# Cross, causal self and cross attention layers, then an MLP

A Trainium2 kernel in Tile, and a series of changes to it. Each change is traced through the code, then its result is given.

The kernel runs 48 attention items, three layers for each of sixteen sequences, in the sequence given by `ORDER`, and then eight MLP groups of two sequences each. For an item, TensorE forms score blocks in PSUM, ScalarE takes their exponential into `pt` tiles, and a second set of matmuls multiplies these by `va`, whose 32 columns per head carry 16 head values and a column that yields the softmax sum. The result is copied to `av_sb`; DMAs through the DRAM tile `hop` regroup the head values into `oT` and the sums into `sums`, and the reciprocals come back through `inv_hop` as `inv`. Two `va` buffers alternate between items, and Tile derives all semaphores from the reads and writes of each tile. The sums and their reciprocals are also accumulated in `seen`, and a branch at the end recomputes with `shifted_layers` if any grew too large.

## The inputs

The reference program's inputs, by name, type and shape:

~~~text
x: float32 [16, 256, 256]
ctx_1024: float32 [16, 256, 256]
mask_BxS2_bf1: bool [16, 256]
L0_xattn_Wq: float32 [256, 256]
L0_xattn_Wk: float32 [256, 256]
L0_xattn_Wv: float32 [256, 256]
L0_xattn_Wo: float32 [256, 256]
L0_xattn_g_q: float32 [256]
L0_xattn_g_c: float32 [256]
L0_xattn_g_out: float32 [256]
L1_xattn_ln1_g: float32 [256]
L1_xattn_ln1_b: float32 [256]
L1_xattn_sa_wq: float32 [256, 256]
L1_xattn_sa_bq: float32 [256]
L1_xattn_sa_wk: float32 [256, 256]
L1_xattn_sa_bk: float32 [256]
L1_xattn_sa_wv: float32 [256, 256]
L1_xattn_sa_bv: float32 [256]
L1_xattn_sa_wo: float32 [256, 256]
L1_xattn_sa_bo: float32 [256]
L1_xattn_ln2_g: float32 [256]
L1_xattn_ln2_b: float32 [256]
L1_xattn_ca_wq: float32 [256, 256]
L1_xattn_ca_bq: float32 [256]
L1_xattn_ca_wk: float32 [256, 256]
L1_xattn_ca_bk: float32 [256]
L1_xattn_ca_wv: float32 [256, 256]
L1_xattn_ca_bv: float32 [256]
L1_xattn_ca_wo: float32 [256, 256]
L1_xattn_ca_bo: float32 [256]
L1_xattn_ln3_g: float32 [256]
L1_xattn_ln3_b: float32 [256]
L1_xattn_fc1_w: float32 [256, 1024]
L1_xattn_fc1_b: float32 [1024]
L1_xattn_fc2_w: float32 [1024, 256]
L1_xattn_fc2_b: float32 [256]
~~~

## The kernel

This version passes the check below. Parts that the changes do not touch are left out, as marked.

~~~python
from contextlib import ExitStack
import concourse.bass as bass
import concourse.tile as tile
from concourse import mybir
from concourse.masks import make_identity
from concourse._compat import with_exitstack
F32 = mybir.dt.float32
U8 = mybir.dt.uint8
I32 = mybir.dt.int32
AF = mybir.ActivationFunctionType
ALU = mybir.AluOpType
AX = mybir.AxisListType
P = 128
B, S, D = 16, 256, 256
H, HD = 16, 16
FF = 1024
NC = S // P
KC = D // P
NT = H // 4
SCALE = HD ** -0.5
EPS_RMS = 1e-6
EPS_LN = 1e-5
BIG = 2.0 ** 66
SUM_HIGH = 1e20
N_ATT = 3 * B
ORDER = [int(n) for n in "000001010102210210210121021012210101021212122222"]
Y_LIVE = 8
PT_LIVE = 6
HT_LIVE = 3
# ... lines 30 to 32 left out
NVEC = 32
(R_SAV, R_CAV, R_SAO, R_CAO, R_FC2, R_GOUT) = range(0, 6 * D, D)
NROW = 6 * D
SWAP = [(i // HD) * HD + (i + HD // 2) % HD for i in range(32)]
def attended(j):
    b = ORDER[:j].count(ORDER[j])
    return b, [i for i in range(N_ATT) if ORDER[i] == ORDER[j] - 1][b] if ORDER[j] else None
def turned_ahead():
    slots = {}
    def place(j, tried):
        for m in range(j - 3, max(attended(j)[1] + 2, j - 8), -1):
            if ORDER[m] != 1 and m not in tried:
                tried.add(m)
                if m not in slots or place(slots[m], tried):
                    slots[m] = j
                    return True
        return False
# ... lines 50 to 75 left out
):
    nc = tc.nc
    const = ctx.enter_context(tc.tile_pool(name="const", bufs=1))
    small = ctx.enter_context(tc.tile_pool(name="small", bufs=4))
    work = tc.alloc_tile_pool(name="work", bufs=2)
    def ctile(shape, name, dtype=F32):
        return const.tile(shape, dtype, tag=name, name=name)
# ... lines 83 to 85 left out
    def rows_of(b):
        return cur[:, NC * b : NC * b + NC, :]
# ... lines 88 to 90 left out
    def batch(b):
        xTs[b] = work.tile([P, KC, S], F32, tag="xT", name=f"xT{b}", bufs=3)
        yTs[b] = work.tile([P, KC, S], F32, tag="yT", name=f"yT{b}", bufs=Y_LIVE)
        ys[b] = work.tile([P, NC, D], F32, tag="y", name=f"y{b}", bufs=3)
        return [
            (rows_of(b), x[b].rearrange("(c p) d -> p c d", p=P)),
            (ys[b], y[b].rearrange("(c p) d -> p c d", p=P)),
            (xTs[b], xt[b].rearrange("(k p) s -> p k s", p=P)),
            (yTs[b], yt[b].rearrange("(k p) s -> p k s", p=P)),
        ]
    def load(b, order=(0, 1, 2, 3)):
        pieces = batch(b)
        for n in order:
            nc.sync.dma_start(out=pieces[n][0], in_=pieces[n][1])
    def load_w(t, aps, eng):
        at = 0
        for a in aps:
            m = a.shape[1]
            eng.dma_start(out=t[:, :, at : at + m], in_=a.rearrange("(k p) n -> p k n", p=P))
            at += m
# ... lines 111 to 132 left out
    dram = ctx.enter_context(tc.tile_pool(name="dram", bufs=2, space=bass.MemoryType.DRAM))
    vas = [ctile([P, NC, H, 32], f"va_{i}") for i in range(2)]
    psS = tc.alloc_tile_pool(name="psS", bufs=2, space=bass.MemoryType.PSUM)
    psA = tc.alloc_tile_pool(name="psA", bufs=1, space=bass.MemoryType.PSUM)
    psD = tc.alloc_tile_pool(name="psD", bufs=3, space=bass.MemoryType.PSUM)
    def dense_ps():
        return psD.tile([P, 512], F32, tag="d", name="d")
# ... lines 140 to 144 left out
    zeros = work.tile([P, 512], F32, tag="inv", name="zeros")
# ... lines 146 to 148 left out
    def fold_bias(items):
        ps = dense_ps()
        for k in range(KC):
            for j, (t, at, vcol) in enumerate(items):
                nc.tensor.matmul(
                    ps[32 * j : 32 * j + 32, :D],
                    lhsT=vec[:, vcol + k : vcol + k + 1].to_broadcast([P, 32]),
                    rhs=t[:, k, at : at + D],
                    start=(k == 0), stop=(k == KC - 1), skip_group_check=True,
                )
        sb = work.tile([P, 2 * D], F32, tag="a", name="fold")
        nc.scalar.copy(sb[:, :D], ps[:, :D])
        hop = dram.tile([4, D], F32, tag="fold", name="fold_hop")
        nc.sync.dma_start(out=hop, in_=sb[0:P:32, :D])
        return hop
    def fold_back(hop):
        cols = small.tile([P, 4, KC], F32, tag="cols", name="cols")
        nc.sync.dma_start(
            out=cols.rearrange("p j t -> p (j t)"),
            in_=hop.rearrange("j (m p) -> p (j m)", p=P),
        )
        return cols
    qk_cols = vec[:, V_QK : V_QK + 8].rearrange("p (n t) -> p n t", t=KC)
    def fold_att(cols, row_v):
        for n, j in ((0, 0), (1, 1), (2, 3)):
            nc.vector.tensor_tensor(qk_bias[:, n], cols[:, j], qk_cols[:, n], ALU.add)
        nc.vector.tensor_copy(qk_bias[:, 3], qk_cols[:, 3])
        row = bias_sb[:, R_SAV : R_SAV + D]
        nc.vector.tensor_tensor(row, row_v, row, ALU.add)
    def fold_fc1(cols):
        nc.vector.tensor_tensor(
            fb1.rearrange("p (j t) -> p j t", t=KC), cols,
            vec[:, V_FC1B : V_FC1B + FF // P].rearrange("p (j t) -> p j t", t=KC), ALU.add,
        )
    def fold_gain(w, cols, vcol, chunks=range(KC), eng=nc.vector):
        for k in chunks:
            eng.tensor_scalar(
                w[:, k, cols], w[:, k, cols], vec[:, vcol + k : vcol + k + 1], None, ALU.mult
            )
    def inv_sqrt(src, eps, tag, r=None):
        if r is None:
            r = small.tile([P, NC], F32, tag=f"r_{tag}", name=f"r_{tag}")
        nc.gpsimd.tensor_scalar(r, src, eps, None, ALU.add)
        nc.gpsimd.tensor_tensor(r, r, nhalf, ALU.pow)
        return r
    def mean_squares(src, tag):
        ms = small.tile([P, NC], F32, tag=f"ms_{tag}", name=f"ms_{tag}")
        for c in range(NC):
            sq = work.tile([P, D], F32, tag="sq", name="sq", bufs=1)
            nc.vector.scalar_tensor_tensor(
                sq, src[:, c, :], 1.0 / D, src[:, c, :], ALU.mult, ALU.mult,
                accum_out=ms[:, c : c + 1],
            )
        return ms
    def ln_stats(src):
        st = small.tile([P, NC, 6], F32, tag="bst", name="bst")
        mv = small.tile([P, NC, 2], F32, tag="bmv", name="bmv")
        for c in range(NC):
            nc.vector.bn_stats(st[:, c, :], src[:, c, :])
            nc.vector.bn_aggr(mv[:, c, :], st[:, c, :])
        return mv, inv_sqrt(mv[:, :, 1], EPS_LN, "ln")
    def ln_apply(src, mv, r, pool):
        xn = pool.tile([P, NC, D], F32, tag="xn", name="xn")
        for c in range(NC):
            nc.vector.tensor_scalar(
                xn[:, c, :], src[:, c, :], mv[:, c, 0:1], r[:, c : c + 1],
                ALU.subtract, ALU.mult,
            )
        return xn
    def turn_tile():
        return work.tile([P, 4, KC, NC, 32], F32, tag="hT", name="hT", bufs=HT_LIVE)
    def turn_ps(src):
        ps = dense_ps()
        for c in range(NC):
            for k in range(KC):
                nc.tensor.transpose(
                    ps[:, k * S + c * P : k * S + (c + 1) * P],
                    src[:, c, k * P : (k + 1) * P], ident,
                )
        return ps
    def turned(src):
        ps = turn_ps(src)
        t = turn_tile()
        nc.scalar.copy(
            t.rearrange("p q k c i -> p (k c) q i"),
            ps.rearrange("p (k q i) -> p k q i", q=4, i=32),
        )
        return t
    def pieces_out(xn):
        t = work.tile([P, 4, KC, NC, 32], F32, tag="a", name="turn")
        for k in range(KC):
            nc.vector.transpose(
                t[:, :, k].rearrange("p g c i -> p c g i"),
                xn[:, :, k * P : (k + 1) * P].rearrange("p c (g j) -> p c g j", j=32),
            )
        hop = dram.tile([P, 4, KC * NC * 32], F32, tag="turn", name="turn_hop")
        nc.sync.dma_start(out=hop, in_=t.rearrange("p g k c i -> p g (k c i)"))
        return hop
    def pieces_in(t, hop):
        for g in range(4):
            nc.sync.dma_start(
                out=t[32 * g : 32 * g + 32].rearrange("p q k c i -> p q (k c i)"),
                in_=hop.rearrange("(q j) g f -> g j q f", j=32)[g],
            )
    def by_groups(t):
        return t.rearrange("p (c q i) -> p c q i", c=NC, i=32)
    def all_tokens(src, k, like=None):
        if len(src.shape) == 3:
            return src[:, k], like
        if like is not None:
            like = by_groups(like)
        return src[:, :, k].rearrange("p q c i -> p c q i"), like
    def some_tokens(src, k, c, j):
        if len(src.shape) == 3:
            return src[:, k, c * P + j : c * P + j + 32]
        return src[:, j // 32, k, c, :]
    def add_bias(t, row):
        nc.gpsimd.tensor_tensor(
            t, t, bias_sb[:, row : row + D].unsqueeze(1).to_broadcast([P, NC, D]), ALU.add
        )
    def by_feature(src, w, at, ts=range(KC)):
        ps = dense_ps()
        for t in ts:
            for k in range(KC):
                for j in range(0, P, 32):
                    tokens, o = all_tokens(src, k, ps[j : j + 32, t * S : (t + 1) * S])
                    nc.tensor.matmul(
                        o, lhsT=w[:, k, at + t * P + j : at + t * P + j + 32], rhs=tokens,
                        start=(k == 0), stop=(k == KC - 1), skip_group_check=True,
                    )
        return ps.rearrange("p (t s) -> p t s", s=S)
    def by_token(src, w, at):
        ps = dense_ps()
        for c in range(NC):
            for k in range(KC):
                for j in range(0, P, 32):
                    nc.tensor.matmul(
                        ps[j : j + 32, c * D : (c + 1) * D],
                        lhsT=some_tokens(src, k, c, j), rhs=w[:, k, at : at + D],
                        start=(k == 0), stop=(k == KC - 1), skip_group_check=True,
                    )
        return ps.rearrange("p (c d) -> p c d", d=D)
    class Att:
        def __init__(self, i):
# ... lines 293 to 298 left out
            self.x = rows_of(self.b)
            self.va = vas[i % 2]
            if self.causal:
                self.blocks = [[(0, 0)], [(0, 1), (1, 1)], [(1, 0)]]
                self.parts = [[(0, 0)], [(0, 1)], [(1, 1), (1, 0)]]
            else:
                self.blocks = [[(t, kc)] for t in range(KC) for kc in range(NC)]
                self.parts = self.blocks
            self.pts = {}
        def stats_x(self):
            self.pad = pads[self.b % 2]
            self.rx = self.pad[0][:, :NC]
            inv_sqrt(mean_squares(self.x, "x"), EPS_RMS, "x", self.rx)
        def stats_y(self):
            self.ry = inv_sqrt(mean_squares(ys.pop(self.b), "y"), EPS_RMS, "y")
            self.sy = small.tile([P, NC], F32, tag="sy", name="sy")
            nc.gpsimd.tensor_scalar(self.sy, self.ry, SCALE, 1.0, ALU.mult, ALU.mult)
        def stats(self):
            if self.layer == 0:
                self.stats_x()
                self.stats_y()
            else:
                self.mv, self.r = ln_stats(self.x)
        def spread(self):
            self.rq = work.tile([P, S], F32, tag="rq", name="rq")
            ps = psA.tile([P, 2, S], F32, tag="A", name="A").rearrange("p i s -> p (i s)")
            for c in range(NC):
                for j in range(0, P, 32):
                    nc.tensor.matmul(
                        ps[j : j + 32, c * P : (c + 1) * P],
                        lhsT=self.rx[:, c : c + 1].to_broadcast([P, 32]), rhs=ident,
                        start=True, stop=True, skip_group_check=True,
                    )
            nc.scalar.copy(self.rq, ps[:, :S])
        def send(self):
            if self.layer == 0 and self.i > 1:
                nc.vector.transpose(self.pad[1], self.pad[0])
                self.rq_hop = dram.tile([S], F32, tag="rq", name="rq_hop")
                for c in range(NC):
                    nc.sync.dma_start(
                        out=self.rq_hop[c * P : (c + 1) * P].rearrange("(g j) -> g j", j=32),
                        in_=self.pad[1][c:P:32],
                    )
        def receive(self):
            if self.layer == 0 and self.i > 1:
                self.rq = work.tile([P, S], F32, tag="rq", name="rq")
                nc.sync.dma_start(out=self.rq, in_=self.rq_hop.partition_broadcast(P))
        def norm(self):
            if self.layer > 0:
                self.xn = ln_apply(self.x, self.mv, self.r, work)
        def keep(self):
            if self.layer > 0:
                add_bias(self.x, R_SAO if self.layer == 1 else R_CAO)
        def turn(self):
            if self.layer == 0:
                self.hT = xTs.pop(self.b)
            else:
                self.hT = turned(self.xn)
            self.kvT = self.hT if self.layer == 1 else yTs[self.b]
        def pieces_out(self):
            self.norm()
            self.hop = pieces_out(self.xn)
        def pieces_in(self):
            self.hT = turn_tile()
            pieces_in(self.hT, self.hop)
            self.kvT = self.hT if self.layer == 1 else yTs[self.b]
        def rotated(self, ps, n):
            bias = qk_bias[:, 2 * (self.layer - 1) + n, :]
            a = work.tile([P, KC, S], F32, tag="a", name="a")
# ... lines 368 to 371 left out
            u = work.tile([P, KC, S], F32, tag="u", name="u", bufs=1)
# ... lines 373 to 375 left out
            for t, table in ((a, cos_t), (u, sin_t)):
                nc.vector.tensor_tensor(
                    t, t, table.unsqueeze(1).to_broadcast([P, KC, S]), ALU.mult
                )
            return a, u
        def q(self, both=True):
            ps = by_feature(self.hT, self.w, 0)
            self.qm = work.tile([P, KC, 2, S], F32, tag="qm", name="qm", bufs=2)
            if self.layer == 0:
                rq = self.rq.unsqueeze(1).to_broadcast([P, KC, S])
                for i in range(2):
                    nc.vector.scalar_tensor_tensor(
                        self.qm[:, :, i, :], ps, parity[i], rq, ALU.mult, ALU.mult
                    )
                return
            a, u = self.rotated(ps, 0)
            nc.vector.tensor_tensor(a, a, u, ALU.add)
            nc.vector.tensor_scalar(self.qm[:, :, 0, :], a, parity[0], None, ALU.mult)
            self.rotated_q = a
            if both:
                nc.vector.tensor_scalar(self.qm[:, :, 1, :], a, parity[1], None, ALU.mult)
        def second_mask(self):
            if self.layer > 0:
                nc.scalar.activation(
                    self.qm[:, :, 1, :], self.rotated_q, AF.Copy, scale=parity[1]
                )
        def first_qk(self):
            self.qm = work.tile([P, KC, 2, S], F32, tag="qm", name="qm", bufs=2)
            self.kT = work.tile([P, KC, S], F32, tag="kT", name="kT", bufs=2)
            ps = by_feature(self.hT, self.w, 0)
            self.spread()
            for t in range(KC):
                nc.scalar.copy(self.kT[:, t], by_feature(self.kvT, self.w, D, [t])[:, t])
            self.stats_y()
            for t in range(KC):
                for i in range(2):
                    nc.vector.scalar_tensor_tensor(
                        self.qm[:, t, i, :], ps[:, t], parity[i], self.rq, ALU.mult, ALU.mult
                    )
        def k(self):
            ps = by_feature(self.kvT, self.w, D)
            self.kT = work.tile([P, KC, S], F32, tag="kT", name="kT", bufs=2)
            if self.layer > 0:
                a, u = self.rotated(ps, 1)
                nc.vector.tensor_tensor(self.kT, a, u, ALU.add)
            else:
                nc.scalar.copy(self.kT, ps)
        def v(self):
            ps = by_token(self.kvT, self.w, 2 * D)
            va = self.va
            if self.layer == 0:
                m2 = slice(NC * self.b, NC * self.b + NC)
                nc.gpsimd.tensor_copy(
                    va[:, :, :, 16], mask01[:, m2].unsqueeze(2).to_broadcast([P, NC, H])
                )
                for c in range(NC):
                    nc.vector.tensor_scalar(
                        va[:, c, :, 0:HD], ps[:, c, :].rearrange("p (h d) -> p h d", d=HD),
                        self.ry[:, c : c + 1],
                        mask01[:, NC * self.b + c : NC * self.b + c + 1], ALU.mult, ALU.mult,
                    )
            else:
                row = R_SAV if self.layer == 1 else R_CAV
                nc.gpsimd.memset(va[:, :, :, 16], 1.0)
                nc.vector.tensor_tensor(
                    va[:, :, :, 0:HD], ps.rearrange("p c (h d) -> p c h d", d=HD),
                    bias_sb[:, row : row + D].rearrange("p (h d) -> p h d", d=HD)
                    .unsqueeze(1).to_broadcast([P, NC, H, HD]),
                    ALU.add,
                )
        def scores(self, n):
            units = self.blocks[n]
            kc = units[0][1]
            q0 = kc * P if self.causal else 0
            m = S - q0
            w = 2 * m * len(units)
            pss = [psS.tile([P, 2, 512], F32, tag="S", name="S") for g in range(2)]
            for u, (t, _) in enumerate(units):
                for g, ps in enumerate(pss):
                    for j in range(2):
                        r = slice(32 * (2 * g + j), 32 * (2 * g + j) + 32)
                        nc.tensor.matmul(
                            ps[:, j, 2 * m * u : 2 * m * (u + 1)]
                            .rearrange("p (i s) -> p i s", i=2),
                            lhsT=self.kT[r, t, kc * P : (kc + 1) * P],
                            rhs=self.qm[r, t, :, q0:S], start=True, stop=True,
                        )
            pts = []
            for ps in pss:
                pt = work.tile([P, 2, 512], F32, tag="pt", name="pt", bufs=PT_LIVE)
                pts.append(pt)
                scale = self.sy[:, kc : kc + 1] if self.layer == 0 else SCALE
                nc.scalar.activation(pt[:, :, :w], ps[:, :, :w], AF.Exp, scale=scale)
            for u, unit in enumerate(units):
                cols = slice(2 * m * u, 2 * m * (u + 1))
                self.pts[unit] = [pt[:, :, cols] for pt in pts]
                if self.causal:
                    for pt in self.pts[unit]:
                        diag = pt.rearrange("p j (i s) -> p j i s", i=2)[:, :, :, 0:P]
                        nc.gpsimd.affine_select(
                            out=diag, in_=diag, compare_op=ALU.is_ge, fill=0.0, base=0,
                            pattern=[[0, 2], [0, 2], [1, P]], channel_multiplier=-1,
                        )
        def values(self, n):
            for unit in self.parts[n]:
                self.value(*unit)
        def value(self, t, kc):
            pts = self.pts.pop((t, kc))
            q0 = kc * P if self.causal else 0
            m = S - q0
            kcs = [unit[1] for part in self.parts for unit in part if unit[0] == t]
            first, final = kc == kcs[0], kc == kcs[1]
            if first:
                self.av = psA.tile([P, 2, S], F32, tag="A", name="A")
            for i in range(2):
                for r in range(4):
                    nc.tensor.matmul(
                        self.av[32 * r : 32 * r + 32, i, q0:S],
                        lhsT=self.va[:, kc, 8 * t + 2 * r + i, :],
                        rhs=pts[r // 2][:, r % 2, i * m : (i + 1) * m],
                        start=(first and i == 0), stop=final, skip_group_check=True,
                    )
            if final and t == 0:
                self.av_sb = work.tile([P, KC, 2, S], F32, tag="av", name="av")
                self.sums = work.tile([P, 2, 2 * H], F32, tag="sums", name="sums")
                self.oT = work.tile([P, KC, S], F32, tag="oT", name="oT")
                self.hop = dram.tile([KC, 2, P, S], F32, tag="hop", name="hop")
                self.take(t, nc.scalar.copy)
        def take(self, t, copy):
            av = self.av_sb[:, t]
            copy(av, self.av)
            nc.sync.dma_start(out=self.hop[t].rearrange("i p q -> p i q"), in_=av)
        def end(self, copy=nc.vector.tensor_copy):
            self.take(1, copy)
            heads = self.hop.rearrange("t i (r e) q -> (t i r) e q", e=32)
            nc.sync.dma_start(
                out=self.sums[:, 0],
                in_=heads[:, HD, :].rearrange("g (a b) -> g a b", b=2 * H),
            )
            for t in range(KC):
                nc.sync.dma_start(out=self.oT[:, t], in_=heads[8 * t : 8 * t + 8, :HD])
        def invert(self, beside=lambda: None):
            sums = self.sums
            if self.layer == 0:
                nc.vector.tensor_scalar(sums[:, 0], sums[:, 0], 1e-30, None, ALU.max)
            nc.vector.reciprocal(sums[:, 1], sums[:, 0])
            hop = dram.tile([KC, 8, S], F32, tag="inv", name="inv_hop")
            nc.sync.dma_start(
                out=hop.rearrange("t g (a b) -> (t g a) b", b=2 * H), in_=sums[:, 1]
            )
            beside()
            self.inv = work.tile([P, KC, S], F32, tag="inv", name="inv")
            for t in range(KC):
                nc.sync.dma_start(
                    out=self.inv[:, t], in_=hop[t].unsqueeze(1).to_broadcast([8, HD, S])
                )
        def divide(self):
            nc.gpsimd.tensor_tensor(seen, seen, self.sums, ALU.add)
            nc.vector.tensor_tensor(self.oT, self.oT, self.inv, ALU.mult)
        def project(self):
            res = by_token(self.oT, self.w_o, 0)
            if self.layer == 0:
                self.s0 = work.tile([P, NC, D], F32, tag="s0", name="s0")
                nc.vector.tensor_tensor(self.s0, res, self.x, ALU.add)
                self.ro = inv_sqrt(mean_squares(self.s0, "o"), EPS_RMS, "o")
            else:
                nc.vector.tensor_tensor(self.x, res, self.x, ALU.add)
        def finish(self):
            if self.layer == 0:
                for c in range(NC):
                    nc.vector.scalar_tensor_tensor(
                        self.x[:, c, :], self.s0[:, c, :], self.ro[:, c : c + 1],
                        bias_sb[:, R_GOUT : R_GOUT + D], ALU.mult, ALU.mult,
                    )
    atts = {}
    def att(i):
        if i is not None and 0 <= i < N_ATT:
            return atts.setdefault(i, Att(i))
        return None
    def do(i, *names):
        a = att(i)
        for name in names:
            if a is not None:
                getattr(a, name)()
# ... lines 560 to 563 left out
    def up_a(i, j):
        return fc1_sb[:, j, i * H1 : (i + 1) * H1]
    def down_b(j, l):
        return fc2_sb[:, 4 * j : 4 * j + 4, l * H2 : (l + 1) * H2]
# ... lines 568 to 582 left out
    class Mlp:
        def __init__(self, g, pool):
            self.g, self.pool = g, pool
            self.a = {}
            self.xs = [rows_of(2 * g + i) for i in range(2)]
        def stats(self):
            self.st = [ln_stats(x) for x in self.xs]
        def norm(self):
            self.xns = [ln_apply(x, *st, self.pool) for x, st in zip(self.xs, self.st)]
        def keep(self):
            for x in self.xs:
                add_bias(x, R_FC2)
        def new_hT(self):
            t = self.pool.tile([P, 2, 4, KC, NC, 32], F32, tag="qm", name="hT3")
            self.hT = [t[:, i] for i in range(2)]
        def turn(self, copy=nc.scalar.copy):
            self.new_hT()
            for t, xn in zip(self.hT, self.xns):
                ps = turn_ps(xn)
                copy(
                    t.rearrange("p q k c i -> p (k c) q i"),
                    ps.rearrange("p (k q i) -> p k q i", q=4, i=32),
                )
        def pieces_out(self):
            self.hops = [pieces_out(xn) for xn in self.xns]
        def pieces_in(self):
            self.new_hT()
            for t, hop in zip(self.hT, self.hops):
                pieces_in(t, hop)
        def part(self, k, i):
            return all_tokens(self.hT[i], k)[0]
        def mix(self, tag="av", bufs=None):
            b = self.part
            if tag == "av":
                ts = self.pool.tile([P, 4, S], F32, tag=tag, name="ts")
                self.ts = [ts[:, i] for i in range(4)]
            else:
                pairs = [
                    self.pool.tile([P, 2, S], F32, tag=tag, name="ts", bufs=bufs)
# ... lines 622 to 631 left out
        def up_product(self, n, banks, a, b, first):
            for c in range(4):
                o = banks[c // 2][:, (c % 2) * S : (c % 2 + 1) * S]
                nc.tensor.matmul(
                    o if len(b.shape) == 2 else by_groups(o),
                    lhsT=a[:, c * P : (c + 1) * P], rhs=b,
                    start=(first and c % 2 == 0), stop=True, skip_group_check=True,
                )
        def half(self, i, j, tag=None):
            if tag is not None:
                t = self.pool.tile([P, 4, S], F32, tag=tag, name=f"g{i}{j}")
                return [t[:, 0:2], t[:, 2:4]]
            if i == 0:
                return [
                    self.pool.tile([P, 2, S], F32, tag="yT", name=f"g{i}{j}", bufs=Y_LIVE)
                    for _ in range(2)
                ]
            t = self.pool.tile([P, 4, S], F32, tag="pt", name=f"g{i}{j}", bufs=PT_LIVE)
            return [t[:, 0:2], t[:, 2:4]]
        def keep_sum(self, i, j, banks):
            self.a[i, j] = self.half(i, j)
            for t, ps in zip(self.a[i, j], banks):
                nc.scalar.copy(t.rearrange("p c s -> p (c s)"), ps)
        def add_sum(self, i, j, banks):
            for t, ps in zip(self.a[i, j], banks):
                f = t.rearrange("p c s -> p (c s)")
                nc.vector.tensor_tensor(f, f, ps, ALU.add)
        def keep_or_add(self, i, j, banks):
            (self.add_sum if (i, j) in self.a else self.keep_sum)(i, j, banks)
        def gelu(self, i, j):
            banks = self.X if (i, j) == (0, 1) else None
            for c in range(4):
                t = self.a[i, j][c // 2][:, c % 2]
                src = t if banks is None else banks[c // 2][:, (c % 2) * S : (c % 2 + 1) * S]
                f = 4 * j + c
                nc.scalar.activation(t, src, AF.Gelu_apprx_tanh, bias=fb1[:, f : f + 1])
        def up(self, n):
            b, ts = self.part, getattr(self, "ts", None)
            if n == 1:
                self.X = psS.tile([P, 2, 512], F32, tag="S", name="upX")
                self.X = [self.X[:, i] for i in range(2)]
                self.up_product(1, self.X, up_a(0, 0), b(0, 0), True)
                self.keep_or_add(0, 0, self.X)
            elif n == 5:
                self.Z = psS.tile([P, 2, 512], F32, tag="S", name="upZ")
                self.Z = [self.Z[:, i] for i in range(2)]
                self.up_product(5, self.Z, up_s[0], ts[0], True)
                self.keep_sum(1, 1, self.Z)
            elif n == 6:
                self.up_product(6, self.X, up_s[1], ts[1], False)
                self.keep_sum(1, 0, self.X)
            elif n == 2:
                w = [dense_ps() for _ in range(2)]
                self.up_product(2, w, up_a(0, 1), b(1, 0), True)
                self.keep_or_add(0, 0, w)
            elif n == 7:
# ... lines 688 to 692 left out
            elif n == 4:
                self.up_product(4, self.X, up_a(1, 1), ts[3], False)
                self.a[0, 1] = self.half(0, 1)
        def ups(self, *steps):
            for n in steps:
                if isinstance(n, tuple):
                    self.gelu(*n)
                else:
                    self.up(n)
        def sum_a(self, n, tags=(None, None)):
            if n == 1:
                self.s = {1: self.half(1, 2, tags[0]), 2: self.half(1, 3, tags[1])}
                self.s[3] = self.a[1, 0]
                self.s[4] = self.s[2]
# ... lines 707 to 714 left out
        def down_product(self, ps, a, b, first):
            for c in range(NC):
                for f in range(4):
                    nc.tensor.matmul(
                        ps[:, c, :], lhsT=a[f // 2][:, f % 2, c * P : (c + 1) * P],
                        rhs=b[:, f, :], start=(first and c == 0 and f == 0), stop=True,
                        skip_group_check=True,
                    )
        def quarter(self, i, l):
            cols = slice(l * H2, (l + 1) * H2)
            return self.res[i][:, :, cols], self.xs[i][:, :, cols]
        def down(self, n):
            def bank(pool, tag):
                t = pool.tile([P, 512], F32, tag=tag, name=tag)
                return t[:, : NC * H2].rearrange("p (c d) -> p c d", d=H2)
            def begin(i, l, ps):
                res, x = self.quarter(i, l)
                nc.vector.tensor_tensor(res, ps, x, ALU.add)
            def end(i, l, ps):
                res, _ = self.quarter(i, l)
                nc.vector.tensor_tensor(res, res, ps, ALU.add)
            def store(i, l=None):
                cols = slice(0, D) if l is None else slice(l * H2, (l + 1) * H2)
                nc.sync.dma_start(
                    out=out[2 * self.g + i].rearrange("(c p) d -> p c d", p=P)[:, :, cols],
                    in_=self.res[i][:, :, cols],
                )
            last = self.g == B // 2 - 1
            if n == 1:
                self.res = [
                    self.pool.tile([P, NC, D], F32, tag="s0", name="res") for _ in range(2)
                ]
                if last:
                    self.X = psS.tile([P, 2, 512], F32, tag="S", name="downX")
                    self.X = self.X[:, 0, : NC * H2].rearrange("p (c d) -> p c d", d=H2)
                else:
                    self.X = bank(psA, "A")
                self.down_product(self.X, self.a[0, 0], down_b(0, 0), True)
                begin(0, 0, self.X)
            elif n == 5:
                self.Z = psS.tile([P, 2, 512], F32, tag="S", name="downZ")
                self.Z = self.Z[:, 0, : NC * H2].rearrange("p (c d) -> p c d", d=H2)
                self.down_product(self.Z, self.s[1], down_t[0], True)
                begin(1, 1, self.Z)
            elif n == 6:
                self.down_product(self.X, self.s[2], down_t[1], False)
                begin(0, 1, self.X)
            elif n == 2:
                w = bank(psD, "d")
                self.down_product(w, self.a[0, 1], down_b(1, 0), True)
                end(0, 0, w)
            elif n == 7:
# ... lines 767 to 779 left out
    def count():
        good = small.tile([P, 1], F32, tag="good", name="good", bufs=1)
        nc.vector.tensor_scalar(seen, seen, SUM_HIGH, None, ALU.is_le)
        nc.vector.tensor_reduce(good, seen.rearrange("p a b -> p (a b)"), AX.X, ALU.min)
        ones = small.tile([P, 1], F32, tag="ones", name="ones", bufs=1)
        nc.vector.memset(ones, 1.0)
        return good, ones
    def check(good, ones):
        ps = dense_ps()
        nc.tensor.matmul(ps[:1, :1], lhsT=good, rhs=ones, start=True, stop=True)
        nc.vector.tensor_copy(rows_good, ps[:1, :1])
    mlps = [Mlp(g, work) for g in range(B // 2)]
    combined = combine()
    with tc.manual_schedule():
        idle = psS.tile([P, 2, 512], F32, tag="S", name="idle")[:, 0]
        for n in (512, 384):
            nc.tensor.matmul(idle[:, :n], lhsT=ident, rhs=zeros[:, :n], start=True, stop=True)
        fold_gain(w0_sb, slice(0, D), V_GQ)
        gate = dram.tile([1, 1], F32, tag="gate", name="gate", bufs=1)
        nc.sync.dma_start(out=gate, in_=w0_sb[0:1, KC - 1, 0:1])
        load_w(w0_sb[:, :, 2 * D :], w0[2:], nc.sync)
        nc.sync.dma_start(out=mask_u8, in_=mask)
        load(1)
        load_w(w0o_sb, [w0_o], nc.sync)
        load(2)
        do(0, "stats_x")
        fold_gain(w0_sb, slice(D, 2 * D), V_GC)
        do(0, "turn", "first_qk")
        fold_gain(w0_sb, slice(2 * D, 3 * D), V_GC)
        nc.vector.tensor_copy(mask01, mask_u8)
        for va in vas:
            nc.gpsimd.memset(va[:, :, :, HD:], 1.0)
        do(1, "stats", "turn")
        load(3)
        load_w(sa_sb, sa, nc.sync)
        kept = {}
        for j in range(N_ATT):
            slot = next(i for i in range(max(j - 1, 0), N_ATT + 1) if (ORDER + [0])[i] != 1)
            kept.setdefault(slot, []).append(j)
        due = [(ca_sb[:, :, j * D : (j + 1) * D], ca[j]) for j in (1, 2)] + [(cao_sb, ca_o)]
        for j in range(4):
            cols = slice(j * D, (j + 1) * D)
            due.append((fc1_sb[:, :, cols], fc1[:, cols]))
        for j in range(4):
            due.append((fc2_sb[:, 2 * j : 2 * j + 2], fc2[j * D : (j + 1) * D]))
        due = [(t, w.rearrange("(k p) n -> p k n", p=P)) for t, w in due]
        def load_next(i, later=0):
            n = 1 if i > 1 and ahead is not None and ahead.layer == 0 else later * int(i > 2)
            for t, w in due[:n]:
                nc.gpsimd.dma_start(out=t, in_=w)
            del due[:n]
        turns = turned_ahead()
        for i in range(N_ATT):
# ... lines 833 to 840 left out
            for n in range(len(a.blocks)):
# ... lines 842 to 918 left out
                if i == 0 and n == 0:
                    load(4)
                    nc.sync.dma_start(out=bias_sb, in_=rows.partition_broadcast(P))
                    nc.sync.dma_start(out=turn_sb, in_=turn)
                if i == 0 and n == 1:
                    load_w(ca_sb, ca[:1], nc.sync)
                if i == 1 and n == 0:
                    load_w(sao_sb, [sa_o], nc.sync)
                if i == 1 and n == 2:
                    nc.sync.dma_start(
                        out=rope_sb, in_=rope.rearrange("(c p) t d -> p c t d", p=P)
                    )
# ... lines 931 to 934 left out
                if i == 2 and n == 2:
                    att_cols = fold_back(att_hop)
                    row_v = fc2_sb[:, 0]
                    nc.sync.dma_start(out=row_v, in_=att_hop[2].partition_broadcast(P))
                if i == 2 and n == 3:
                    fold_gain(sa_sb, slice(0, 3 * D), V_G1)
                if i == 3 and n == 3:
                    fold_att(att_cols, row_v)
                if i == 8 and n == 2:
                    fold_gain(ca_sb, slice(0, D), V_G2)
                if i == 11 and n == 3:
                    fc1_hop = fold_bias([(fc1_sb, j * D, V_B3) for j in range(4)])
# ... lines 947 to 950 left out
                if i in (14, 15) and n == 1:
                    fold_gain(fc1_sb, slice(0, FF), V_G3, [i - 14], nc.gpsimd)
                if n == 1 and i > 15 and not a.causal:
                    next(combined, None)
        last = att(N_ATT - 1)
        last.values(-1)
        last.end(nc.scalar.copy)
        mlps[0].up(1)
        do(N_ATT - 2, "divide")
# ... lines 960 to 965 left out
        for g in range(B // 2):
# ... lines 967 to 1001 left out
            if final:
                ahead.sum_a(1, ("qm", "av"))
            this.down(5)
            if final:
# ... lines 1006 to 1026 left out
    tc.no_sync_barrier()
    work.release()
    psD.release()
    psA.release()
    psS.release()
    n_good = nc.values_load(rows_good[0:1, 0:1])
    with tc.If(n_good < P):
        with tc.tile_pool(name="gen", bufs=1) as gen, tc.tile_pool(
            name="gps", bufs=2, space=bass.MemoryType.PSUM
        ) as gps:
            hop = dram.tile([8 * P], F32, tag="qk_row", name="qk_hop", bufs=1)
            nc.sync.dma_start(
                out=hop.rearrange("(n p) -> p n", p=P),
                in_=qk_bias.rearrange("p n t -> p (n t)"),
            )
            qk_row = gen.tile([P, 4, D], F32, tag="qk_row", name="qk_row")
            nc.sync.dma_start(
                out=qk_row.rearrange("p n d -> p (n d)"), in_=hop.partition_broadcast(P)
            )
            shifted_layers(
                tc, gen, gps, small, x, y, cur, ident, mask01, nhalf, bias_sb, qk_row, rope_sb,
                w0_sb, w0o_sb, sa_sb, sao_sb, ca_sb, cao_sb,
            )
        with tc.tile_pool(name="late2", bufs=2) as late2, tc.tile_pool(
# ... lines 1051 to 1068 left out
def shifted_layers(
    tc, pool, psum, small, x, y, cur, ident, mask01, nhalf, bias_sb, qk_row, rope_sb,
    w0_sb, w0o_sb, sa_sb, sao_sb, ca_sb, cao_sb,
):
    nc = tc.nc
    def big_ps():
        return psum.tile([P, 2, 512], F32, tag="big", name="gbig", bufs=3)
    def bank_ps():
        return psum.tile([P, 512], F32, tag="bank", name="gbank", bufs=2)
    def wtile(shape, tag, bufs=1):
        return pool.tile(shape, F32, tag=tag, name=f"g_{tag}", bufs=bufs)
# ... lines 1080 to 1100 left out
    def inv_sqrt(src, eps, tag):
        r = small.tile([P, NC], F32, tag=f"r_{tag}", name=f"r_{tag}")
        nc.gpsimd.tensor_scalar(r, src, eps, None, ALU.add)
        nc.gpsimd.tensor_tensor(r, r, nhalf, ALU.pow)
        return r
    def rms(src, tag):
        ms = small.tile([P, NC], F32, tag=f"ms_{tag}", name=f"ms_{tag}")
        for c in range(NC):
            sq = wtile([P, D], "sq")
            nc.vector.scalar_tensor_tensor(
                sq, src[:, c, :], 1.0 / D, src[:, c, :], ALU.mult, ALU.mult,
                accum_out=ms[:, c : c + 1],
            )
        return inv_sqrt(ms, EPS_RMS, tag)
    def layernorm(src):
        st = small.tile([P, NC, 6], F32, tag="bst", name="bst")
        mv = small.tile([P, NC, 2], F32, tag="bmv", name="bmv")
# ... lines 1118 to 1128 left out
    def turned(src, tag):
        ps = bank_ps()
        for c in range(NC):
            for k in range(KC):
                nc.tensor.transpose(
                    ps[:, k * S + c * P : k * S + (c + 1) * P],
                    src[:, c, k * P : (k + 1) * P], ident,
                )
        t = wtile([P, KC, S], tag)
        nc.scalar.copy(t.rearrange("p k s -> p (k s)"), ps)
        return t
    def project(qT, kT, w):
        qk = big_ps()
        v = bank_ps()
# ... lines 1143 to 1171 left out
    def attend(pad, v, causal, w_o):
# ... lines 1173 to 1273 left out
        den = small.tile([P, NC, H], F32, tag="den", name="den")
# ... lines 1275 to 1348 left out
def kernel(**inputs):
# ... lines 1350 to 1395 left out
    ap = {
        k[3:]: nc.dram_tensor(k, a.shape, mybir.dt.from_np(a.dtype), kind="ExternalInput").ap()
        for k, a in arrays.items()
    }
    out = nc.dram_tensor("out", (B, S, D), F32, kind="ExternalOutput").ap()
# ... lines 1401 to 1411 left out
~~~

## The check

Each version is built for the chip and then run in the instruction-level simulator with its race detector on. The run must end, and the outputs must be finite and agree with the reference within bounds. A version can fail by a data race (a PSUM bank conflict among them), a semaphore race, a deadlock, NaN or inf, wrong values, a read of memory that it has not written, or a refusal by the build. The simulator fills memory that was never written with NaN and refuses most reads of bytes that still belong to an earlier tile. Tile gives a tile its slot at its first write; tiles of one tag take their slots in the order in which the code first writes them, while other ready work may be reordered; a deadlock over slots is found when the kernel is built.

## Change 1, to the kernel above

~~~diff
--- before.py
+++ after.py
@@ -426,19 +426,19 @@
             if self.layer == 0:
                 m2 = slice(NC * self.b, NC * self.b + NC)
                 nc.gpsimd.tensor_copy(
-                    va[:, :, :, 16], mask01[:, m2].unsqueeze(2).to_broadcast([P, NC, H])
+                    va[:, :, :, 1], mask01[:, m2].unsqueeze(2).to_broadcast([P, NC, H])
                 )
                 for c in range(NC):
                     nc.vector.tensor_scalar(
-                        va[:, c, :, 0:HD], ps[:, c, :].rearrange("p (h d) -> p h d", d=HD),
+                        va[:, c, :, 0::2], ps[:, c, :].rearrange("p (h d) -> p h d", d=HD),
                         self.ry[:, c : c + 1],
                         mask01[:, NC * self.b + c : NC * self.b + c + 1], ALU.mult, ALU.mult,
                     )
             else:
                 row = R_SAV if self.layer == 1 else R_CAV
-                nc.gpsimd.memset(va[:, :, :, 16], 1.0)
+                nc.gpsimd.memset(va[:, :, :, 1], 1.0)
                 nc.vector.tensor_tensor(
-                    va[:, :, :, 0:HD], ps.rearrange("p c (h d) -> p c h d", d=HD),
+                    va[:, :, :, 0::2], ps.rearrange("p c (h d) -> p c h d", d=HD),
                     bias_sb[:, row : row + D].rearrange("p (h d) -> p h d", d=HD)
                     .unsqueeze(1).to_broadcast([P, NC, H, HD]),
                     ALU.add,
@@ -496,38 +496,45 @@
                         start=(first and i == 0), stop=final, skip_group_check=True,
                     )
             if final and t == 0:
-                self.av_sb = work.tile([P, KC, 2, S], F32, tag="av", name="av")
+                self.av_sb = work.tile([P, 2, KC, S], F32, tag="av", name="av")
                 self.sums = work.tile([P, 2, 2 * H], F32, tag="sums", name="sums")
                 self.oT = work.tile([P, KC, S], F32, tag="oT", name="oT")
-                self.hop = dram.tile([KC, 2, P, S], F32, tag="hop", name="hop")
                 self.take(t, nc.scalar.copy)
         def take(self, t, copy):
-            av = self.av_sb[:, t]
+            av = self.av_sb[:, :, t]
             copy(av, self.av)
-            nc.sync.dma_start(out=self.hop[t].rearrange("i p q -> p i q"), in_=av)
+        def heads_in(self, t):
+            for i in range(2):
+                nc.sync.dma_start(
+                    out=self.oT[64 * i : 64 * i + 64, t], in_=self.av_sb[0:P:2, i, t]
+                )
+        def take_last(self, copy=nc.vector.tensor_copy):
+            self.take(1, copy)
+        def sums_in(self):
+            for i in range(2):
+                nc.sync.dma_start(
+                    out=self.sums[64 * i : 64 * i + 64, 0],
+                    in_=self.av_sb[1:P:32, i].rearrange("p t (a b) -> p (t a) b", b=2 * H),
+                )
         def end(self, copy=nc.vector.tensor_copy):
-            self.take(1, copy)
-            heads = self.hop.rearrange("t i (r e) q -> (t i r) e q", e=32)
-            nc.sync.dma_start(
-                out=self.sums[:, 0],
-                in_=heads[:, HD, :].rearrange("g (a b) -> g a b", b=2 * H),
-            )
-            for t in range(KC):
-                nc.sync.dma_start(out=self.oT[:, t], in_=heads[8 * t : 8 * t + 8, :HD])
+            self.take_last(copy)
+            self.sums_in()
+            self.heads_in(0)
+            self.heads_in(1)
         def invert(self, beside=lambda: None):
             sums = self.sums
             if self.layer == 0:
                 nc.vector.tensor_scalar(sums[:, 0], sums[:, 0], 1e-30, None, ALU.max)
             nc.vector.reciprocal(sums[:, 1], sums[:, 0])
-            hop = dram.tile([KC, 8, S], F32, tag="inv", name="inv_hop")
+            hop = dram.tile([8, KC, S], F32, tag="inv", name="inv_hop")
             nc.sync.dma_start(
-                out=hop.rearrange("t g (a b) -> (t g a) b", b=2 * H), in_=sums[:, 1]
+                out=hop.rearrange("g t (a b) -> (g t a) b", b=2 * H), in_=sums[:, 1]
             )
             beside()
             self.inv = work.tile([P, KC, S], F32, tag="inv", name="inv")
             for t in range(KC):
                 nc.sync.dma_start(
-                    out=self.inv[:, t], in_=hop[t].unsqueeze(1).to_broadcast([8, HD, S])
+                    out=self.inv[:, t], in_=hop[:, t].unsqueeze(1).to_broadcast([8, HD, S])
                 )
         def divide(self):
             nc.gpsimd.tensor_tensor(seen, seen, self.sums, ALU.add)
@@ -808,7 +815,7 @@
         fold_gain(w0_sb, slice(2 * D, 3 * D), V_GC)
         nc.vector.tensor_copy(mask01, mask_u8)
         for va in vas:
-            nc.gpsimd.memset(va[:, :, :, HD:], 1.0)
+            nc.gpsimd.memset(va[:, :, :, 1::2], 1.0)
         do(1, "stats", "turn")
         load(3)
         load_w(sa_sb, sa, nc.sync)
~~~

The change has `v` put head values in even columns of `va` and the sum column at 1, and replaces the DRAM tile `hop` by `heads_in` and `sums_in`, which read `av_sb` directly. Two things are to be checked: whether `sums`, `inv_hop` and `inv` keep one head order that matches `oT`, and whether the strided partitions of `av_sb` hold exactly the values and sums that `v` laid out.

`sums_in` reads partitions 1, 33, 65 and 97 of `av_sb`, one per `r`, as `p (t a) b`, so partition 64i + 16r + 8t + a of `sums` receives them. With g = 4i + r this is 16g + 8t + a, the order in which `"g t (a b) -> (g t a) b"` writes `inv_hop`. `hop[:, t]` broadcasts row g to partitions 16g to 16g + 15 of `inv[:, t]`. `heads_in` moves row 32r + 2e to `oT` partition 64i + 16r + e, which is 16g + e, the place that `heads` gave it before the change, so every quotient pairs one head with its own sum.

`0::2` names 16 of 32 columns, so element e sits in column 2e and leaves column 1 to the mask or the ones. Columns 3 to 31 odd hold 1.0 from `va[:, :, :, 1::2]`, and items 0 and 1, both layer 0, fill the even ones before any read. `take` precedes the DMAs, and Tile orders them behind it. Only dim 0 of each source steps partitions, as the Trainium skill's DMA page requires.

Verdict: it passes the check.

Result: the version passed the check.

## Change 2, to the kernel above

~~~diff
--- before.py
+++ after.py
@@ -451,15 +451,19 @@
             w = 2 * m * len(units)
             pss = [psS.tile([P, 2, 512], F32, tag="S", name="S") for g in range(2)]
             for u, (t, _) in enumerate(units):
-                for g, ps in enumerate(pss):
-                    for j in range(2):
-                        r = slice(32 * (2 * g + j), 32 * (2 * g + j) + 32)
-                        nc.tensor.matmul(
-                            ps[:, j, 2 * m * u : 2 * m * (u + 1)]
-                            .rearrange("p (i s) -> p i s", i=2),
-                            lhsT=self.kT[r, t, kc * P : (kc + 1) * P],
-                            rhs=self.qm[r, t, :, q0:S], start=True, stop=True,
-                        )
+                for half in range(2):
+                    keys = slice(64 * half, 64 * half + 64)
+                    at = slice(kc * P + 64 * half, kc * P + 64 * half + 64)
+                    for g, ps in enumerate(pss):
+                        for j in range(2):
+                            r = slice(32 * (2 * g + j), 32 * (2 * g + j) + 32)
+                            nc.tensor.matmul(
+                                ps[keys, j, 2 * m * u : 2 * m * (u + 1)]
+                                .rearrange("p (i s) -> p i s", i=2),
+                                lhsT=self.kT[r, t, at],
+                                rhs=self.qm[r, t, :, q0:S],
+                                start=True, stop=True, skip_group_check=True,
+                            )
             pts = []
             for ps in pss:
                 pt = work.tile([P, 2, 512], F32, tag="pt", name="pt", bufs=PT_LIVE)
~~~

The change splits each score matmul in `scores` into two, each taking 64 keys of `kT` and writing 64 partitions of the `S` tile. Two things are to be checked: whether each half's `start=True` leaves intact the scores already written to the same bank, and whether `keys` and `at` together place every key of the block in the partition that `va` pairs with it.

Each `S` tile is `[P, 2, 512]` in fp32, so index `j` selects one 2 KiB bank. A half writes 64 partitions, which are quadrants 0 and 1 or quadrants 2 and 3. The Trainium skill's PSUM page says that a starting matmul clears written bits, not data, over its bank and the quadrants it writes, so half 1 does not reach half 0. In the causal block `[(0, 1), (1, 1)]`, m is 128 and the two units fill columns 0 to 255 and 256 to 511. The second unit clears the first's bits in its quadrants, but the data stays, and no later matmul adds to it because each contraction is finished in one instruction.

`keys` covers partitions 0 to 63 and then 64 to 127, while `at` takes keys 128kc to 128kc + 63 and then the next 64. Partition p therefore holds key 128kc + p, the token that `v` puts, from `by_token`, in partition p of `va[:, kc]`. All 128 partitions of both banks are written before `nc.scalar.activation` reads `ps[:, :, :w]`, and Tile makes it wait for all of these matmuls.

Verdict: it passes the check.

Result: the version passed the check.

## Change 3, to the kernel above

~~~diff
--- before.py
+++ after.py
@@ -430,7 +430,7 @@
                 )
                 for c in range(NC):
                     nc.vector.tensor_scalar(
-                        va[:, c, :, 0:HD], ps[:, c, :].rearrange("p (h d) -> p h d", d=HD),
+                        va[:, c, :, 0::2], ps[:, c, :].rearrange("p (h d) -> p h d", d=HD),
                         self.ry[:, c : c + 1],
                         mask01[:, NC * self.b + c : NC * self.b + c + 1], ALU.mult, ALU.mult,
                     )
~~~

The change makes `v` write layer 0's head values to the even columns of `va` instead of columns 0 to 15, leaving the mask copy and the other layers as they were. Two things are to be checked: whether column 16 of `va` holds the mask when `value` reads it, and whether the rows `end` takes through `heads[:, :HD]` are those that carry layer 0's head values.

In layer 0 `nc.gpsimd.tensor_copy` writes the mask to column 16 of `va`, and the `tensor_scalar` after it writes columns 0, 2, up to 30. Column 16 is among them, and Tile keeps the two overlapping writes in program order. Column 16 therefore ends with element 8 of each head, and row `HD` of `hop` would hold no masked sum.

`heads[:, :HD]` takes rows 0 to 15, where the even rows carry elements 0 to 7 and the odd rows come from columns 1, 3, up to 15. The memset `va[:, :, :, HD:]` starts at column 16, so it does not write these eight columns, and layer 0's stores no longer do.

Item 0 is layer 0 by `ORDER` and is the first user of `vas[0]`. Its first matmul in `value` loads `lhsT=self.va[:, kc, 8 * t + 2 * r + i, :]`, all 32 columns, eight of them never written. This read comes before the displaced mask can reach `sums`, so the run stops on `vas[0]`.

Verdict: it reads memory that it has not written, or goes out of bounds.

Result: the version read memory that it had not written, or went out of bounds.

~~~text
RuntimeError: Attempt to read data for sbuf tensor va_0_99 (id: 26) accessed memory that's partially uninitialized
~~~

## Change 4, on top of change 1

~~~diff
--- before.py
+++ after.py
@@ -436,9 +436,9 @@
                     )
             else:
                 row = R_SAV if self.layer == 1 else R_CAV
-                nc.gpsimd.memset(va[:, :, :, 1], 1.0)
+                nc.gpsimd.memset(va[:, :, :, 16], 1.0)
                 nc.vector.tensor_tensor(
-                    va[:, :, :, 0::2], ps.rearrange("p c (h d) -> p c h d", d=HD),
+                    va[:, :, :, 0:HD], ps.rearrange("p c (h d) -> p c h d", d=HD),
                     bias_sb[:, row : row + D].rearrange("p (h d) -> p h d", d=HD)
                     .unsqueeze(1).to_broadcast([P, NC, H, HD]),
                     ALU.add,
@@ -451,15 +451,19 @@
             w = 2 * m * len(units)
             pss = [psS.tile([P, 2, 512], F32, tag="S", name="S") for g in range(2)]
             for u, (t, _) in enumerate(units):
-                for g, ps in enumerate(pss):
-                    for j in range(2):
-                        r = slice(32 * (2 * g + j), 32 * (2 * g + j) + 32)
-                        nc.tensor.matmul(
-                            ps[:, j, 2 * m * u : 2 * m * (u + 1)]
-                            .rearrange("p (i s) -> p i s", i=2),
-                            lhsT=self.kT[r, t, kc * P : (kc + 1) * P],
-                            rhs=self.qm[r, t, :, q0:S], start=True, stop=True,
-                        )
+                for half in range(2):
+                    keys = slice(64 * half, 64 * half + 64)
+                    at = slice(kc * P + 64 * half, kc * P + 64 * half + 64)
+                    for g, ps in enumerate(pss):
+                        for j in range(2):
+                            r = slice(32 * (2 * g + j), 32 * (2 * g + j) + 32)
+                            nc.tensor.matmul(
+                                ps[keys, j, 2 * m * u : 2 * m * (u + 1)]
+                                .rearrange("p (i s) -> p i s", i=2),
+                                lhsT=self.kT[r, t, at],
+                                rhs=self.qm[r, t, :, q0:S],
+                                start=True, stop=True, skip_group_check=True,
+                            )
             pts = []
             for ps in pss:
                 pt = work.tile([P, 2, 512], F32, tag="pt", name="pt", bufs=PT_LIVE)
~~~

The change returns `v` in the later layers to values in columns 0 to 15 with ones in column 16, and splits each score matmul into two of 64 keys. Two things are to be checked: whether the two halves in `scores` fill every partition of the `S` tile with its own key, and whether `heads_in` and `sums_in` read the rows that `v` fills in every layer.

For each unit the two halves write partitions 0 to 63 and 64 to 127 of the `S` tile, from keys 128kc to 128kc + 63 and the 64 after them. Partition p holds key 128kc + p, and a start in one half clears only bits in its own two quadrants. This place holds.

`heads_in` reads `self.av_sb[0:P:2, i, t]`, the even rows, and `sums_in` reads `self.av_sb[1:P:32, i]`, row 1 of each head, for every layer. Layer 0 fills those. In the version it starts from the later layers did too; now they put elements 0 to 15 in columns 0 to 15 and ones in column 16.

For these items row 1 is the weighted sum of element 1, a signed number that can lie near zero, and `invert` takes its reciprocal as the softmax denominator. `oT` receives elements 0, 2, up to 14, then the real sum from row 16, then rows 18 to 30, whose columns still hold an earlier layer 0 item's values. Every column has been written, so nothing stops the run, and `project` multiplies these false quotients by `w_o` and adds the result to `self.x`. The output is wrong.

Verdict: it gives wrong values.

Result: the version gave wrong values.

~~~text
output 0 (16, 256, 256): relative error 5.501e+02 (under 2e-2 is asked for); farthest at (5, 247, 16): -76810.3203125 for -0.5147189497947693
~~~

## Change 5, to the kernel above

~~~diff
--- before.py
+++ after.py
@@ -436,9 +436,9 @@
                     )
             else:
                 row = R_SAV if self.layer == 1 else R_CAV
-                nc.gpsimd.memset(va[:, :, :, 16], 1.0)
+                nc.gpsimd.memset(va[:, :, :, 1], 1.0)
                 nc.vector.tensor_tensor(
-                    va[:, :, :, 0:HD], ps.rearrange("p c (h d) -> p c h d", d=HD),
+                    va[:, :, :, 0::2], ps.rearrange("p c (h d) -> p c h d", d=HD),
                     bias_sb[:, row : row + D].rearrange("p (h d) -> p h d", d=HD)
                     .unsqueeze(1).to_broadcast([P, NC, H, HD]),
                     ALU.add,
~~~

The change makes `v` in the self- and cross-attention layers write head values to the even columns of `va` and ones to column 1, leaving layer 0 as it was. Two things are to be checked: whether the rows `end` reads into `oT` are those these layers fill with head values, and whether row `HD` of each head in `hop` holds the softmax sum for every layer.

`end` reads `heads[8 * t : 8 * t + 8, :HD]` into `oT`, rows 0 to 15 of each head. In layers 1 and 2 the store to `0::2` puts elements 0 to 7 in columns 0, 2, up to 14 and elements 8 to 15 in columns 16 to 30. Column 1 holds ones, and columns 3 to 15 odd keep what a layer 0 item last stored in `va[:, c, :, 0:HD]`. `oT` thus gets half of the head, the sum in slot 1, and products with another item's values.

The sums come from `heads[:, HD, :]`, row 16. Layer 0 still copies the mask to column 16, so its row holds. In layers 1 and 2 column 16 carries element 8, so row 16 is a signed weighted value that can be close to zero.

`invert` applies its floor of 1e-30 only when `self.layer == 0`, takes the reciprocal, and `divide` multiplies `oT` by it. Items 0 and 1 are layer 0 and, with the memset of `va[:, :, :, HD:]`, filled both buffers, so no unwritten byte is read. The run ends, and `project` adds large false terms to `self.x`.

Verdict: it gives wrong values.

Result: the version gave wrong values.

~~~text
output 0 (16, 256, 256): relative error 3.060e+03 (under 2e-2 is asked for); farthest at (4, 104, 150): 625016.125 for -1.1553175449371338
~~~
